# A change to a kernel

A Trainium2 kernel in raw Bass. Each change is traced through the code before it is run; then its result is given, and at the end why.

## The inputs

From the reference program:

~~~python
kernel_name = 'mk_conv_seq_d4_conv_nchw256_r2_3ae6a3'
~~~

The reference program's inputs, by name, type and shape:

~~~text
x: float32 [4, 128, 96, 96]
L0_conv_mag_w: float32 [128, 128]
L0_conv_mag_b: float32 [128]
L0_conv_phase_w: float32 [256, 256]
L0_conv_phase_b: float32 [256]
L0_conv_mag_gamma: float32 [128]
L0_conv_mag_beta: float32 [128]
L0_conv_mag_mean: float32 [128]
L0_conv_mag_var: float32 [128]
L0_conv_phase_gamma: float32 [256]
L0_conv_phase_beta: float32 [256]
L0_conv_phase_mean: float32 [256]
L0_conv_phase_var: float32 [256]
L0_conv_alpha: float32 [1]
L1_conv_cv1_w: float32 [64, 128]
L1_conv_cv1_b: float32 [64]
L1_conv_scale_w: float32 [1, 64, 1, 1]
L1_conv_in_proj_w: float32 [128, 64]
L1_conv_conv_w: float32 [64, 1, 3, 3]
L1_conv_conv_b: float32 [64]
L1_conv_x_proj_w: float32 [4, 10, 64]
L1_conv_dt_w: float32 [4, 64, 8]
L1_conv_dt_b: float32 [4, 64]
L1_conv_A_logs: float32 [256, 1]
L1_conv_Ds: float32 [256]
L1_conv_ln_g: float32 [64]
L1_conv_ln_b: float32 [64]
L1_conv_out_proj_w: float32 [64, 64]
L1_conv_cv2_w: float32 [128, 64]
L1_conv_cv2_b: float32 [128]
L2_conv_cpe1_w: float32 [128, 1, 3, 3]
L2_conv_cpe1_b: float32 [128]
L2_conv_n1_g: float32 [128]
L2_conv_n1_b: float32 [128]
L2_conv_inproj_w: float32 [128, 128]
L2_conv_inproj_b: float32 [128]
L2_conv_actproj_w: float32 [128, 128]
L2_conv_actproj_b: float32 [128]
L2_conv_dwc_w: float32 [128, 1, 3, 3]
L2_conv_dwc_b: float32 [128]
L2_conv_qk_w: float32 [128, 256]
L2_conv_qk_b: float32 [256]
L2_conv_lepe_w: float32 [128, 1, 3, 3]
L2_conv_lepe_b: float32 [128]
L2_conv_outproj_w: float32 [128, 128]
L2_conv_outproj_b: float32 [128]
L2_conv_cpe2_w: float32 [128, 1, 3, 3]
L2_conv_cpe2_b: float32 [128]
L2_conv_n2_g: float32 [128]
L2_conv_n2_b: float32 [128]
L2_conv_fc1_w: float32 [128, 512]
L2_conv_fc1_b: float32 [512]
L2_conv_fc2_w: float32 [512, 128]
L2_conv_fc2_b: float32 [128]
L3_conv_weight: float32 [128, 128, 3, 3]
~~~

## The kernel

This version passes the check below. Parts that the changes do not touch are left out, as marked.

~~~python
from contextlib import ExitStack
import numpy as np
import concourse.bass as bass
from concourse import mybir
F32 = mybir.dt.float32
BF16 = mybir.dt.bfloat16
ACT = mybir.ActivationFunctionType
ALU = mybir.AluOpType
ds = bass.ds
P = 128
CM = 64
ROWS = 8
HALF = ROWS // 2
BANK = 512
# ... lines 15 to 18 left out
TAPS = [(0, 0), (0, -1), (0, 1), (-1, 0), (1, 0), (-1, -1), (-1, 1), (1, -1), (1, 1)]
# ... lines 20 to 26 left out
CHIP_COLS = ["fc1_o", "mag_s", "mag_o", "mag_ns", "mag_no", "ph_s", "ph_o", "ph_ns", "ph_no", "nalpha", "xz_b",
             "in_o", "act_o", "q_b1", "q_nb", "w3_s", "spare", "zero", "one", "eps", "tiny", "Dsum", "root", "root2"]
def tap_column(tap):
    return 3 * (tap[0] + 1) + tap[1] + 1
def pipelined(eng, count, stages):
    deepest = max(lag for lag, _ in stages)
    def step(t, parity, whole):
        for lag, stage in stages:
            if whole or 0 <= t - lag < count:
                stage(t - lag, (parity - lag) % 2)
    start = min(deepest + 1, count)
    pairs = (count - 1 - start) // 2
    for t in range(start):
        step(t, t % 2, False)
    if pairs >= 2:
        with eng.Fori(0, pairs, 1) as k:
            for u in range(2):
                step(2 * k + (start + u), (start + u) % 2, True)
# ... lines 45 to 50 stand in the diff
    N = S * S
    BLK = ROWS * S
    HC = HALF * S
    SP = S + 2
    NT = BLK // P
    REGION = max(SP * SP, 25 * BLK // 2)
    QUARTER = BLK // 4
# ... lines 58 to 60 left out
    def done(i, b):
        return i * NB + (b + (1 + CREDIT))
    def steps(i, b, each, step):
        return i * (NB * each) + (b * each + step)
    def landed(i, b, p):
        return i * (8 * NB) + (b * 8 + (16 - 8 * p))
    ctx = ExitStack()
    with ctx:
# ... lines 69 to 72 left out
        psum = ctx.enter_context(nc.psum_tensor("psum", [P, 8, BANK], F32))
        def pair(bank):
            return psum[:, bank:bank + 2, 0:HC]
        bu_flat = psum[:, 4:6, :].rearrange("p a c -> p (a c)")[:, 0:BLK]
# ... lines 77 to 81 left out
        def flat(k, b):
            return R[k][:, ds(BLK * b, BLK)]
# ... lines 84 to 86 left out
        def tile(n):
            return work[:, n * BLK:(n + 1) * BLK]
        def region_tile(k, n):
            return R[k][:, n * BLK:(n + 1) * BLK]
        def halves(ap):
            return ap.rearrange("p (a c) -> p a c", a=2)
# ... lines 93 to 108 left out
        w_dt = [mat(f"w_dt{n}") for n in range(2)]
        w_B = [mat(f"w_B{n}") for n in range(2)]
        w_C = [mat(f"w_C{n}") for n in range(2)]
# ... lines 112 to 136 left out
        def col(name, n=0, rows=slice(0, P)):
            return cols[rows, at[name] + n:at[name] + n + 1]
        def tap_weight(conv, tap):
            return col("taps", 9 * convs.index(conv) + tap_column(tap))
        def chain_tap(eng, i, conv, n, k, tile_of):
            def stage(b, p):
                tgt = by_row(tile_of(p))
                eng.wait_ge(tap_done[n - 1], tapped(i, b))
                eng.scalar_tensor_tensor(out=tgt, in0=prow(k, b, *TAPS[n]), scalar=tap_weight(conv, TAPS[n]), in1=tgt,
                                         op0=ALU.mult, op1=ALU.add).then_inc(tap_done[n], 1)
# ... lines 147 to 171 left out
        b_act = signal("b_act", "a")
        c_sets = []
# ... lines 174 to 233 left out
        x_stored = [sem(f"x_stored{n}") for n in range(2)]
        x_shifted = [sem(f"x_shifted{n}") for n in range(2)]
        ti_stored = [sem(f"ti_stored{n}") for n in range(2)]
        ti_shifted = [sem(f"ti_shifted{n}") for n in range(2)]
        shift_begun = sem("shift_begun")
        rows_seen = sem("rows_seen")
# ... lines 240 to 263 left out
        def credit(eng, owner):
            for s, o in block_signals:
                if o == owner:
                    eng.sem_inc(s, CREDIT * (4 if s is g_fc1 or s is g_gelu else 1))
            for n, s in enumerate(tap_done):
                if owner == ("a" if n == 0 else "g" if n in TERM_TAPS else "v"):
                    eng.sem_inc(s, CREDIT)
        def all_done(eng, i, *signals):
            eng.wait_ge(ready, 1)
            for s in signals:
                k = 4 if s is g_fc1 or s is g_gelu else 1
                eng.wait_ge(s, i * (NB * k) + (NB + CREDIT) * k)
# ... lines 276 to 318 left out
        for sweep in range(2):
# ... lines 320 to 328 left out
        def is_first(b):
            return isinstance(b, int) and b == 0
        def following(b):
            return b if isinstance(b, int) and b == NB - 1 else b + 1
        def kcs(p):
            return R[3][:, (2 + 2 * p) * BLK:(4 + 2 * p) * BLK].rearrange("p (n c) -> p n c", n=NT)
# ... lines 335 to 348 left out
        def shifted_rows(p):
            return work[:, 6 * BLK + p * REP:6 * BLK + (p + 1) * REP]
# ... lines 351 to 355 left out
        low_pos = [quarter(14 + p) for p in range(2)]
        low_wide = [R[2][:, (16 + 2 * p) * QUARTER:(18 + 2 * p) * QUARTER] for p in range(2)]
        high = [R[2][:, 5 * BLK + p * 9 * S:5 * BLK + (p + 1) * 9 * S].rearrange("p (r w) -> p r w", w=S)
                for p in range(2)]
        hs_pos = [R[2][:, (30 + 4 * p) * QUARTER:(34 + 4 * p) * QUARTER] for p in range(2)]
# ... lines 361 to 366 stand in the diff
        @block.sync
        def _(sp):
            for dst, src in loads:
                sp.dma_start(dst, src).then_inc(setup_loaded, 16)
            sp.wait_ge(setup_vec, 1)
            for dst, src in late_loads:
                sp.dma_start(dst, src).then_inc(late_loaded, 16)
            for p in range(2):
                sp.sem_inc(h_store[p], 16)
            sp.wait_ge(ready, 1)
            def load_x(i):
                def stage(b, p):
                    if isinstance(b, int) and b < 2:
                        if not isinstance(i, int):
                            sp.wait_ge(g_fc1, steps(i - 1, b, 4, 4 * CREDIT + 4))
                    else:
                        if isinstance(b, int) and b == 2:
                            all_done(sp, i - 1, *G_ALL)
                            sp.sem_inc(rows_seen, 1)
                        sp.wait_ge(l0_high, done(i, b - 2))
                    sp.dma_start(x_tile[p], t["x"][ds(i, 1), :, ds(ROWS * b, ROWS), :]
                                 .rearrange("a c h w -> (a c) (h w)")).then_inc(x_in[p], 16)
                return stage
            def store(i):
                def stage(b, p):
                    sp.wait_ge(h_scale, done(i, b))
                    sp.dma_start(out[ds(i, 1), :, ds(ROWS * b, ROWS), :].rearrange("a c h w -> (a c) (h w)"),
                                 tile(p)).then_inc(h_store[p], 16)
                return stage
            def middle(i):
# ... lines 397 to 401 left out
                def stored_rows(b):
                    return ds(ROWS * SP * b, (ROWS + 2 if isinstance(b, int) and b == NB - 1 else ROWS) * SP)
                def fetch_shifted(conv, b, p, landed_sem):
                    for q in range(4):
                        rows = scratch[conv][:, ds(ROWS * SP * b + 2 * SP * q, GROUP)]
                        sp.dma_start(shifted_rows(p)[32 * q:32 * q + 32, :].rearrange("c (j x) -> c j x", j=4),
                                     rows.rearrange("(j c) x -> c j x", j=4)).then_inc(landed_sem, 16)
                def rows_landed(stored, b, p):
                    if is_first(b):
                        sp.wait_ge(stored[p], landed(i, b, p))
                        sp.sem_inc(rows_seen, 1)
                    if not (isinstance(b, int) and b == NB - 1):
                        sp.wait_ge(stored[1 - p], landed(i, b + 1, 1 - p))
                        sp.sem_inc(rows_seen, 1)
                def store_x(b, p):
                    sp.wait_ge(d_out, done(i, b))
                    sp.dma_start(scratch["cpe1"][:, stored_rows(b)], R[0][:, stored_rows(b)]).then_inc(x_stored[p], 16)
                def load_x_shifted(b, p):
                    rows_landed(x_stored, b, p)
                    sp.wait_ge(e1["conv"], done(i, b - 2))
                    fetch_shifted("cpe1", b, p, x_shifted[p])
                def store_ti(b, p):
                    if is_first(b):
                        sp.wait_ge(borders, i * 5 + 3)
                        sp.sem_inc(rows_seen, 1)
                    sp.wait_ge(e2_ti, done(i, b))
                    sp.dma_start(scratch["dwc"][:, stored_rows(b)], R[3][:, stored_rows(b)]).then_inc(ti_stored[p], 16)
                def load_ti_shifted(b, p):
                    rows_landed(ti_stored, b, p)
                    if is_first(b):
                        sp.wait_ge(e1["conv"], done(i, NB - 1))
                        sp.sem_inc(rows_seen, 1)
# ... lines 434 to 438 left out
                def load_shifted(b, p):
                    if is_first(b):
                        sp.wait_ge(e2_conv, done(i, NB - 1))
                        sp.sem_inc(rows_seen, 1)
                    sp.wait_ge(f2_conv, done(i, b - 2))
                    if is_first(b):
                        sp.sem_inc(rows_seen, 1)
                        sp.wait_ge(v_stored, i * (16 * NB) + 16 * NB)
                    fetch_shifted("lepe", b, p, v_shifted[p])
                def load_ch_table(b, p):
                    sp.wait_ge(f2_qc, done(i, b - 2))
# ... lines 450 to 457 stand in the diff
                    load_shifted(b, b)
                all_done(sp, i, f1_kv)
                for b in range(2):
                    load_ch_table(b, b)
                pipelined(sp, NB - 2, [(0, lambda b, p: load_ch_table(b + 2, p)), (0, lambda b, p: load_shifted(b + 2, p))])
            pipelined(sp, NB, [(0, load_x(0))])
            with sp.Fori(0, B - 1, 1) as i:
                middle(i)
                pipelined(sp, NB, [(0, load_x(i + 1)), (1, store(i))])
            middle(B - 1)
            pipelined(sp, NB, [(0, store(B - 1))])
            for p in range(2):
                sp.wait_ge(h_store[p], 16 + B * NB // 2 * 16)
        @block.gpsimd
        def _(g):
            credit(g, "g")
            g.wait_ge(ready, 1)
            def middle(i):
# ... lines 476 to 480 left out
                all_done(g, i - 1, *G_ALL)
                g.sem_inc(image_begun, 1)
                clear_frame(padded(3), last=2)
                def first_sum(b, p):
                    g.wait_ge(b_first, done(i, b))
                    g.wait_ge(b_second, done(i, b))
                    g.wait_ge(b_taps[3], done(i, b - 2))
                    g.tensor_tensor(tile(4 + p), tile(p), tile(2 + p), ALU.add).then_inc(b_taps[0], 1)
                pipelined(g, NB, [(1, first_sum)])
# ... lines 490 to 510 stand in the diff
                pipelined(g, NB, [(0, gate)])
                def add_term(conv, n):
                    def stage(b, p):
                        g.wait_ge(term_done[n], termed(i, b))
                        g.wait_ge(tap_done[n - 1], tapped(i, b))
                        g.tensor_tensor(chain_tile(conv, n, p), chain_tile(conv, n - 1, p), chain_tile(conv, n, p),
                                        ALU.add).then_inc(tap_done[n], 1)
                    return stage
                all_done(g, i, d_mm)
                clear_frame(padded(3))
                clear_frame(padded(1))
                def ksum(b, p):
                    g.wait_ge(ready, 1)
                    g.wait_ge(f1_k, done(i, b))
                    if isinstance(b, int) and b == 0:
                        g.tensor_copy(region_tile(3, 10), tile(p)).then_inc(f1_ksum, 1)
                    else:
                        g.wait_ge(f1_ksum, done(i, b - 1))
                        g.tensor_tensor(region_tile(3, 10), region_tile(3, 10), tile(p), ALU.add).then_inc(f1_ksum, 1)
                pipelined(g, NB, [(3, ksum)])
                def turned(b, p):
                    g.wait_ge(f2_phiz, done(i, b))
                    g.wait_ge(f2_tab[p], landed(i, b, p))
# ... lines 534 to 536 left out
                def ta(b, p):
                    g.wait_ge(f2_lepe, done(i, b))
                    g.tensor_tensor(tile(2 + p), tile(2 + p), flat(2, b), ALU.mult).then_inc(f2_ta, 1)
# ... lines 540 to 547 left out
        def _(a):
# ... lines 549 to 556 left out
            a.activation(col("l1_A1"), col("l1_A1"), ACT.Exp).then_inc(setup_act, 1)
            a.wait_ge(ready, 1)
            def relus(i):
                def stage(b, p):
                    a.wait_ge(l0_mm, done(i, b))
                    a.wait_ge(l0_out, done(i, b - 2))
                    low = psum[:, 2, 0:QUARTER]
                    a.activation(low_pos[p], low, ACT.Relu, bias=col("mag_o"), scale=col("mag_s"))
                    a.activation(low_neg[p], low, ACT.Relu, bias=col("mag_no"), scale=col("mag_ns"))
                    a.activation(halves(hs_pos[p]), pair(0), ACT.Relu, bias=col("ph_o"), scale=col("ph_s"))
                    a.activation(halves(hs_neg[p]), pair(0), ACT.Relu, bias=col("ph_no"), scale=col("ph_ns"))\
                        .then_inc(l0_relu, 1)
                return stage
            def silu_z(i):
                def stage(b, p):
                    a.wait_ge(a_mm, done(i, b))
                    for half, up in ((slice(0, CM), 0), (slice(CM, P), 1)):
                        a.activation(pad_rows(3, b, half, up=up), rows_of(pair(3))[0:CM], ACT.Identity,
                                     bias=col("xz_b", rows=slice(0, CM)))
                    a.activation(halves(flat(1, b)[CM:P]), pair(3)[CM:P], ACT.Silu, bias=col("xz_b", rows=slice(CM, P)))\
                        .then_inc(a_act, 1)
                return stage
            def scale_out(i, bank):
                def stage(b, p):
                    a.wait_ge(h_mm, done(i, b))
                    a.wait_ge(h_store[p], landed(i, b, p))
                    a.activation(halves(tile(p)), pair(bank(p)), ACT.Copy, scale=col("w3_s")).then_inc(h_scale, 1)
                return stage
            def middle(i):
                def silu_u(b, p):
                    a.wait_ge(b_mm, done(i, b))
                    a.activation(halves(flat(2, b)[0:CM]), pair(2 * p)[0:CM], ACT.Silu, bias=col("l1_cb", rows=slice(0, CM)))
                    turned = R[2][CM:P, 0:N].rearrange("p (w h) -> p h w", h=S)[:, ds(ROWS * b, ROWS), :]
                    a.activation(turned.rearrange("p (a r) w -> p a r w", a=2), rows_of(pair(2 * p))[CM:P], ACT.Silu,
                                 bias=col("l1_cb", rows=slice(CM, P))).then_inc(b_act, 1)
                def first_terms(b, p):
                    a.wait_ge(a_act, done(i, following(b)))
                    a.wait_ge(b_taps[0], done(i, b - 2))
                    for n, signal_of in enumerate((b_first, b_second)):
                        a.activation(by_row(tile(2 * n + p)), prow(3, b, *scan_tap(n)), ACT.Copy, scale=col("l1taps", n))\
                            .then_inc(signal_of, 1)
# ... lines 598 to 623 stand in the diff
                    a.activation(by_row(tile(4 + p))[CM:P], y, ACT.Copy).then_inc(d_turned, 1)
                def squares(b, p):
                    a.wait_ge(d_yc, done(i, b))
                    a.wait_ge(d_norm, done(i, b - 2))
                    a.activation(halves(tile(p)), pair(2 * p), ACT.Square).then_inc(d_sq, 1)
                def root(b, p):
                    a.wait_ge(d_var, done(i, b))
                    a.activation(halves(tile(p)), pair(4), ACT.Ln, bias=col("eps")).then_inc(d_log, 1)
                    a.wait_ge(d_log, done(i, b))
                    a.activation(tile(p), tile(p), ACT.Exp, scale=-0.5).then_inc(d_rstd, 1)
                a.preload_act_table_set("natural_log_exp_and_others")
                all_done(a, i, c_sets[1]["y"])
                pipelined(a, NB, [(0, turned), (2, root), (1, squares)])
                def first_tap(conv, k, tile_of, free):
                    def stage(b, p):
                        free(b)
                        a.activation(by_row(tile_of(p)), prow(k, b), ACT.Identity, scale=tap_weight(conv, TAPS[0]),
                                     bias=col(conv + "_b")).then_inc(tap_done[0], 1)
                    return stage
                def terms(conv, k, lag, rows, used):
# ... lines 644 to 646 left out
                    return [(lag, first_tap(conv, k, lambda p: chain_tile(conv, 0, p), free))] +\
                        [(lag, term(conv, n, k, used)) for n in TERM_TAPS]
                def term(conv, n, k, used):
                    def stage(b, p):
                        if n == TERM_TAPS[-1]:
                            a.wait_ge(used, done(i, b - 2))
                        else:
                            a.wait_ge(tap_done[n + 1], tapped(i, b - 2))
                        a.activation(by_row(chain_tile(conv, n, p)), prow(k, b, *TAPS[n]), ACT.Copy,
                                     scale=tap_weight(conv, TAPS[n])).then_inc(term_done[n], 1)
                    return stage
                def squares(b, p):
                    a.wait_ge(e1["yc"], done(i, b))
                    a.wait_ge(e1["tn"], done(i, b - 2))
                    a.activation(halves(tile(2 + p)), pair(2 + 2 * p), ACT.Square).then_inc(e1["sq"], 1)
                def root(b, p):
                    a.wait_ge(e1["var"], done(i, b))
                    a.activation(halves(tile(2 + p)), pair(6), ACT.Ln, bias=col("eps")).then_inc(e1["log"], 1)
                    a.wait_ge(e1["log"], done(i, b))
                    a.activation(tile(2 + p), tile(2 + p), ACT.Exp, scale=-0.5).then_inc(e1["rstd"], 1)
                def cpe1_centre(b, p):
                    a.wait_ge(d_out, done(i, b))
                    a.wait_ge(e1["t"], done(i, b - 2))
                    a.activation(by_row(tile(p)), prow(0, b), ACT.Identity, scale=tap_weight("cpe1", TAPS[0]),
                                 bias=col("cpe1_b")).then_inc(e1["centre"], 1)
# ... lines 672 to 674 left out
                def silu_act(b, p):
                    a.wait_ge(e2_mm, done(i, b))
                    a.activation(halves(flat(2, b)), pair(2), ACT.Silu, bias=col("act_o")).then_inc(e2_act, 1)
# ... lines 678 to 680 left out
                def dwc_centre(b, p):
                    a.wait_ge(e2_ti, done(i, b))
                    a.wait_ge(e2_sum, done(i, b - 2))
                    a.activation(by_row(tile(p)), prow(3, b), ACT.Identity, scale=tap_weight("dwc", TAPS[0]),
                                 bias=col("dwc_b")).then_inc(e2_centre, 1)
                a.wait_ge(borders, i * 5 + 4)
                pipelined(a, NB, [(0, silu_act), (5, dwc_centre), (7, silu_v)])
                def stage(b, p):
                    a.wait_ge(e2_v, done(i, b))
                    a.wait_ge(f1_mm, done(i, b - 2))
                    a.activation(by_row(region_tile(3, p)), prow(0, b), ACT.Copy).then_inc(f1_stage, 1)
                def key_exp(b, p):
# ... lines 693 to 695 left out
                    a.activation(tile(2 + p), tile(p), ACT.Relu, scale=-1.0).then_inc(f1_min, 1)
                    a.wait_ge(f1_min, done(i, b))
                    a.activation(tile(2 + p), tile(2 + p), ACT.Exp, scale=-1.0).then_inc(f1_exp, 1)
# ... lines 699 to 702 left out
                def query_exp(b, p):
# ... lines 704 to 708 left out
                    a.activation(region_tile(3, 8 + p), region_tile(3, 8 + p), ACT.Exp, scale=-1.0).then_inc(f2_exp, 1)
                def reciprocal(b, p):
                    a.wait_ge(f2_den, done(i, b))
                    a.activation(pair(2), pair(2), ACT.Ln, bias=col("tiny")).then_inc(f2_log, 1)
                    a.wait_ge(f2_log, done(i, b))
                    a.activation(pair(2), pair(2), ACT.Exp, scale=-1.0).then_inc(f2_z, 1)
                all_done(a, i, f1_kv)
                a.preload_act_table_set("natural_log_exp_and_others")
                def lepe_centre(b, p):
                    a.wait_ge(f2_lepe, done(i, b - 2))
                    a.activation(by_row(tile(4 + p)), prow(0, b), ACT.Identity, scale=tap_weight("lepe", TAPS[0]),
                                 bias=col("lepe_b")).then_inc(f2_centre, 1)
                pipelined(a, NB, [(0, query_exp), (1, reciprocal), (1, lepe_centre)])
                def g_squares(b, p):
                    a.wait_ge(g_yc, done(i, b))
                    a.wait_ge(g_tn, done(i, b - 2))
                    a.activation(halves(tile(2 + p)), pair(2), ACT.Square).then_inc(g_sq, 1)
                def g_root(b, p):
                    a.preload_act_table_set("natural_log_exp_and_others")
                    a.wait_ge(g_var, done(i, b))
                    a.activation(halves(tile(2 + p)), pair(6), ACT.Ln, bias=col("eps")).then_inc(g_log, 1)
                    a.wait_ge(g_log, done(i, b))
                    a.activation(tile(2 + p), tile(2 + p), ACT.Exp, scale=-0.5).then_inc(g_rstd, 1)
                def gelu(j):
                    def stage(b, p):
                        a.wait_ge(g_fc1, steps(i, b, 4, 4 * CREDIT + j + 1))
                        a.activation(halves(tile(4 + j)), pair(0), ACT.Gelu, bias=col("fc1_o", j)).then_inc(g_gelu, 1)
                    return stage
                def sign(b, p):
                    a.wait_ge(g_x3, done(i, b))
                    a.activation(signs()[:, ds(ROWS * b + 1, ROWS), 1:1 + S],
                                 flat(3, b).rearrange("p (r w) -> p r w", w=S), ACT.Sign).then_inc(g_sign, 1)
                all_done(a, i, f2_lepe, f2_ta)
                tap, first, second = terms("cpe2", 1, 0, f2_t2, g_t)
# ... lines 743 to 753 left out
        def _(pe):
# ... lines 755 to 773 left out
            def product(bank, terms):
                for s in range(2):
                    for n, (weights, moving) in enumerate(terms):
                        last = pe.matmul(psum[:, bank + s, 0:HC], weights[:, :], moving(s),
                                         start=(n == 0), stop=(n == len(terms) - 1))
                return last
            def flat_rows(k, b):
                return lambda s: R[k][:, ds(BLK * b + HC * s, HC)]
# ... lines 782 to 794 left out
            def l0(i):
                def stage(b, p):
                    pe.wait_ge(l0_high, done(i, b))
                    pe.wait_ge(l0_relu, done(i, b - 1))
                    product(0, [(ph_a, lambda s: high[p][:, 1 + HALF * s:1 + HALF * (s + 1), :]),
                                (ph_b, lambda s: high[p][:, HALF * s:HALF * (s + 1), :])])
                    pe.matmul(psum[:, 2, 0:QUARTER], magT[:, :], low_wide[p][:, 0::2], start=True, stop=True)\
                        .then_inc(l0_mm, 1)
                return stage
            def xz(i):
                def stage(b, p):
                    pe.wait_ge(l0_out, done(i, b))
                    pe.wait_ge(a_act, done(i, b - 1))
                    product(3, [(w_xz, image_rows(0, b))]).then_inc(a_mm, 1)
                return stage
            def l3(i, bank, lag):
                def stage(b, p):
                    pe.wait_ge(g_sign, done(i, following(b)))
                    pe.wait_ge(h_scale, done(i, b - lag))
                    for s in range(2):
                        for n, (dh, dw) in enumerate(TAPS):
                            k = tap_column((dh, dw))
                            last = pe.matmul(psum[:, bank(p) + s, 0:HC], w3[:, P * k:P * (k + 1)],
                                             signs()[:, ds(ROWS * b + (1 + dh + HALF * s), HALF), 1 + dw:1 + dw + S],
                                             start=(n == 0), stop=(n == 8))
                    last.then_inc(h_mm, 1)
                return stage
            def middle(i):
                def l1_conv(b, p):
                    pe.wait_ge(b_act, done(i, b - 2))
                    pe.wait_ge(b_taps[3], done(i, b))
# ... lines 826 to 849 stand in the diff
                    pe.wait_ge(d_turned, done(i, b))
                    product(2 * p, [(cen64, static(tile(4 + p)))]).then_inc(d_yc, 1)
                def var(b, p):
                    pe.wait_ge(d_sq, done(i, b))
                    pe.wait_ge(d_log, done(i, b - 1))
                    product(4, [(avg128, static(tile(p)))]).then_inc(d_var, 1)
                def l1_out(b, p):
                    pe.wait_ge(d_gate, done(i, b))
                    pe.wait_ge(d_out, done(i, b - 1))
                    product(6, [(w_l1out, flat_rows(1, b))]).then_inc(d_mm, 1)
                pipelined(pe, NB, [(4, l1_out), (2, var), (1, yc)])
                def convolve(b, p):
                    pe.wait_ge(e1["t"], done(i, b - 1))
                    pe.wait_ge(x_shifted[p], i * (32 * NB) + (b * 32 + (64 - 32 * p)))
                    pe.sem_inc(shift_begun, 1)
                    shifted_taps("cpe1", 0, p, True).then_inc(e1["conv"], 1)
                def centre(b, p):
                    pe.wait_ge(e1["t"], done(i, b))
                    pe.wait_ge(e1["tn"], done(i, b - 2))
                    product(2 + 2 * p, [(cen128, image_rows(1, b))]).then_inc(e1["yc"], 1)
                def var(b, p):
                    pe.wait_ge(e1["sq"], done(i, b))
                    pe.wait_ge(e1["log"], done(i, b - 1))
                    product(6, [(avg128, static(tile(2 + p)))]).then_inc(e1["var"], 1)
                all_done(pe, i, d_norm)
                pipelined(pe, NB, [(3, centre), (4, var), (1, convolve)])
                def in_act(b, p):
# ... lines 877 to 879 left out
                    product(2, [(w_act, flat_rows(2, b))]).then_inc(e2_mm, 1)
                def dwc(b, p):
                    pe.wait_ge(ti_shifted[p], i * (32 * NB) + (b * 32 + (64 - 32 * p)))
                    pe.wait_ge(e2_sum, done(i, b - 2))
                    pe.sem_inc(shift_begun, 1)
# ... lines 885 to 897 left out
                def kv_sum(b, p):
# ... lines 899 to 901 left out
                    pe.sem_inc(f1_sum_begun, 1)
                    turned = kcs(p).rearrange("p n (w c) -> p n w c", w=2)
                    for n in range(NT):
                        first = isinstance(b, int) and b == 0 and n == 0
# ... lines 906 to 920 left out
                    last = pe.matmul(psum[:, 6, 300:301], region_tile(3, 10)[:, P * n:P * (n + 1)], col("one"),
                                     start=(n == 0), stop=(n == NT - 1))
# ... lines 923 to 929 left out
                def query(b, p):
                    pe.wait_ge(f2_phi, done(i, b - 1))
                    product(0, [(w_q, image_rows(0, b))]).then_inc(f2_q, 1)
                def denominator(b, p):
                    pe.wait_ge(f2_phi, done(i, b))
                    pe.wait_ge(f2_phiz, done(i, b - 1))
                    product(2, [(kmean, static(tile(p)))]).then_inc(f2_den, 1)
# ... lines 937 to 945 left out
                def convolve(b, p):
                    pe.wait_ge(v_shifted[p], i * (32 * NB) + (b * 32 + (64 - 32 * p)))
                    pe.sem_inc(shift_begun, 1)
# ... lines 949 to 962 left out
                def up(j):
                    def stage(b, p):
                        if j == 0:
                            pe.wait_ge(g_tn, done(i, b))
                        pe.wait_ge(g_gelu, steps(i, b, 4, 4 * CREDIT + j))
                        product(0, [(fc1[:, P * j:P * (j + 1)], flat_rows(2, b))]).then_inc(g_fc1, 1)
                    return stage
                def down(j):
                    def stage(b, p):
                        if j == 0:
                            pe.wait_ge(g_x3, done(i, b - 1))
                        pe.wait_ge(g_gelu, steps(i, b, 4, 4 * CREDIT + j + 1))
                        for s in range(2):
                            last = pe.matmul(psum[:, 4 + s, 0:HC], fc2[:, P * j:P * (j + 1)], static(tile(4 + j))(s),
                                             start=(j == 0), stop=(j == 3))
                        if j == 3:
                            last.then_inc(g_fc2, 1)
# ... lines 980 to 993 left out
        def _(v):
            credit(v, "v")
            count = [0]
# ... lines 997 to 1061 left out
            v.sem_inc(ready, 1)
            def begin(i, over):
                def split(b, p):
                    xr = x_tile[p].rearrange("p (r w) -> p r w", w=S)
                    pairs = pair_sum[p].rearrange("p (r w) -> p r w", w=S // 2)
# ... lines 1067 to 1069 left out
                    v.wait_ge(x_in[p], landed(i, b, p))
                    v.tensor_tensor(pairs, xr[:, :, 0::2], xr[:, :, 1::2], ALU.add).then_inc(l0_steps, 1)
                    v.wait_ge(l0_steps, steps(i, b, 3, 1))
                    v.tensor_tensor(quads, pairs[:, 0::2, :], pairs[:, 1::2, :], ALU.add).then_inc(l0_steps, 1)
# ... lines 1074 to 1083 left out
                def join(b, p):
# ... lines 1085 to 1088 left out
                    v.scalar_tensor_tensor(out=low_pos[p], in0=low_neg[p], scalar=col("nalpha"), in1=low_pos[p],
                                           op0=ALU.mult, op1=ALU.add).then_inc(l0_join, 1)
                    v.scalar_tensor_tensor(out=hs_pos[p], in0=hs_neg[p], scalar=col("nalpha"), in1=hs_pos[p],
                                           op0=ALU.mult, op1=ALU.add).then_inc(l0_join, 1)
# ... lines 1093 to 1096 left out
                    v.tensor_tensor(prow(0, b).rearrange("p (r e) w -> p r e w", e=2),
                                    hs_pos[p].rearrange("p (r e w) -> p r e w", e=2, w=S),
                                    out_low.rearrange("p (r w) -> p r w", w=S).unsqueeze(2).broadcast_to((P, HALF, 2, S)),
                                    ALU.add).then_inc(l0_out, 1)
                pipelined(v, NB, [(0, split), (2, join)])
            def middle(i):
                def scan_tap_stage(n):
                    def stage(b, p):
                        sofar = by_row(tile(4 + p))
                        v.wait_ge(b_taps[n - 2], done(i, b))
                        if n == 4:
                            v.wait_ge(b_mm, done(i, b - 2))
                        v.scalar_tensor_tensor(out=by_row(tile(6 + p)) if n == 4 else sofar,
                                               in0=prow(3, b, *scan_tap(n)), scalar=col("l1taps", n), in1=sofar,
# ... lines 1111 to 1141 stand in the diff
                                           in1=flat(3, b)[0:CM], op0=ALU.mult, op1=ALU.add).then_inc(d_rows, 1)
                def normalise(b, p):
                    v.wait_ge(d_rstd, done(i, b))
                    v.wait_ge(d_gate, done(i, b - 2))
                    v.tensor_tensor(halves(tile(2 + p)), halves(tile(p)), pair(2 * p), ALU.mult).then_inc(d_norm, 1)
                def residual(b, p):
                    v.wait_ge(d_mm, done(i, b))
                    for s in range(2):
                        x = prow(0, b, rows=HALF, skip=HALF * s)
                        last = v.scalar_tensor_tensor(out=x, in0=pair(6)[:, s].rearrange("p (r w) -> p r w", w=S),
                                                      scalar=col("cv2_b"), in1=x, op0=ALU.add, op1=ALU.add)
                    last.then_inc(d_out, 1)
                all_done(v, i, c_sets[1]["y"])
                pipelined(v, NB, [(5, residual), (3, normalise), (0, rows)])
                def add_taps(b, p):
                    v.wait_ge(side_taps, sided(i, "cpe1", b, 2))
                    v.wait_ge(e1["conv"], done(i, b))
                    v.tensor_tensor(prow(1, b).rearrange("p (a r) w -> p a r w", a=2), by_rows(tile(p)),
                                    rows_of(pair(0)), ALU.add).then_inc(e1["t"], 1)
                def normalise(b, p):
                    v.wait_ge(e1["rstd"], done(i, b))
                    v.tensor_tensor(halves(flat(2, b)), halves(tile(2 + p)), pair(2 + 2 * p), ALU.mult)\
                        .then_inc(e1["tn"], 1)
                def side_tap(conv, k, acc, n, centre):
                    def stage(b, p):
                        if n == 1:
                            v.wait_ge(centre, done(i, b))
                        else:
                            v.wait_ge(side_taps, sided(i, conv, b, 1))
                        v.scalar_tensor_tensor(out=by_row(tile(acc + p)), in0=prow(k, b, *TAPS[n]),
                                               scalar=tap_weight(conv, TAPS[n]), in1=by_row(tile(acc + p)),
                                               op0=ALU.mult, op1=ALU.add).then_inc(side_taps, 1)
# ... lines 1174 to 1177 left out
                def ti(b, p):
                    v.wait_ge(e2_mm, done(i, b))
                    v.tensor_scalar(prow(3, b).rearrange("p (a r) w -> p a r w", a=2), rows_of(pair(0)), col("in_o"),
                                    None, ALU.add).then_inc(e2_ti, 1)
# ... lines 1182 to 1190 left out
                def key_in(b, p):
# ... lines 1192 to 1195 left out
                    v.tensor_tensor(by_tile(tile(p)), token_psum(p)[:, :, 0:P],
                                    kbias[:, :].unsqueeze(1).broadcast_to((P, NT, P)), ALU.add).then_inc(f1_bias, 1)
# ... lines 1198 to 1201 left out
                def key_turned(b, p):
                    v.wait_ge(f1_k, done(i, b))
                    v.wait_ge(f1_tab[p], landed(i, b, p))
# ... lines 1205 to 1225 left out
                def add_taps(b, p):
# ... lines 1227 to 1229 left out
                    v.tensor_tensor(halves(tile(2 + p)), halves(tile(4 + p)), pair(4), ALU.add).then_inc(f2_lepe, 1)
                def query_phi(b, p):
                    v.wait_ge(f2_exp, done(i, b))
                    v.wait_ge(f2_qs, done(i, b - 2))
                    v.scalar_tensor_tensor(out=halves(tile(p)), in0=pair(0), scalar=col("q_b1"),
                                           in1=halves(region_tile(3, 8 + p)), op0=ALU.add, op1=ALU.max).then_inc(f2_phi, 1)
                def weigh(b, p):
                    v.wait_ge(f2_z, done(i, b))
                    v.tensor_tensor(halves(tile(p)), halves(tile(p)), pair(2), ALU.mult).then_inc(f2_phiz, 1)
# ... lines 1239 to 1347 left out
~~~

## The check

Each version is built for the chip and then run in the instruction-level simulator with its race detector on. The run must end, and the outputs must be finite and agree with the reference within bounds. A version can fail by a data race, a semaphore race, a deadlock, NaN or inf, wrong values, a read of memory that it has not written, or a refusal by the build. The simulator fills memory that was never written with NaN and refuses most reads of bytes that still belong to an earlier tile.

## Change 1, to the kernel above

~~~diff
--- before.py
+++ after.py
@@ -45,6 +45,24 @@
         start += 2 * pairs
     for t in range(start, count + deepest):
         step(t, t % 2, False)
+def chained(eng, count, stages):
+    deepest = max(lag for lag, _ in stages)
+    def step(t):
+        for lag, stage in stages:
+            if 0 <= t - lag < 2 * count:
+                stage((t - lag) // count, (t - lag) % count, (t - lag) % 2)
+    for t in range(deepest + 2):
+        step(t)
+    for sweep, (start, stop) in enumerate(((deepest + 2, count), (count + deepest + 2, 2 * count))):
+        pairs = (stop - start) // 2
+        if pairs >= 2:
+            with eng.Fori(0, pairs, 1) as k:
+                for u in range(2):
+                    for lag, stage in stages:
+                        stage(sweep, 2 * k + (start + u - lag - sweep * count), (start + u - lag) % 2)
+            start += 2 * pairs
+        for t in range(start, stop + deepest + (2 if sweep == 0 else 0)):
+            step(t)
 def build(nc, t, out):
     B, _, S, _ = t["x"].shape
     NB = S // ROWS
@@ -361,6 +379,11 @@
         hs_neg = [R[2][:, (38 + 4 * p) * QUARTER:(42 + 4 * p) * QUARTER] for p in range(2)]
         low_neg = [quarter(46 + p) for p in range(2)]
         out_low = R[2][:, 48 * QUARTER:50 * QUARTER]
+        def scanned(eng, i, sweep, key, b, back):
+            if sweep == 1 and isinstance(b, int) and b < back:
+                eng.wait_ge(c_sets[0][key], done(i, NB - back + b))
+            else:
+                eng.wait_ge(c_sets[sweep][key], done(i, b - back))
         def sweep_block(sweep, b):
             return b if sweep == 0 else b * (-1) + (NB - 1)
         block = ctx.enter_context(nc.Block())
@@ -450,8 +473,8 @@
                     sp.wait_ge(f2_qs, done(i, b - 2))
                     sp.dma_start(R[3][:, 2 * p * BLK:(2 * p + 2) * BLK],
                                  t["tab_ch"][ds(b, 1), :, :].rearrange("a p n -> (a p) n")).then_inc(f2_tab[p], 16)
-                pipelined(sp, NB, [(2, load_x_shifted), (0, store_x)])
-                pipelined(sp, NB, [(2, load_ti_shifted), (0, store_ti)])
+                pipelined(sp, NB, [(3, load_x_shifted), (0, store_x)])
+                pipelined(sp, NB, [(3, load_ti_shifted), (0, store_ti)])
                 pipelined(sp, NB, [(0, store_v)])
                 pipelined(sp, NB, [(0, load_tok_table)])
                 for b in range(2):
@@ -490,21 +513,19 @@
                 all_done(g, i - 1, h_mm)
                 g.sem_inc(image_begun, 1)
                 clear_frame(padded(0))
-                for sweep in range(2):
+                def du(sweep, b, p):
                     c = c_sets[sweep]
-                    def du(b, p):
-                        g.wait_ge(c["step"], done(i, b))
-                        g.wait_ge(c["bu"], done(i, b - 2))
-                        g.tensor_tensor(tile(2 + p), tile(p), flat(2, sweep_block(sweep, b)), ALU.mult)\
-                            .then_inc(c["du"], 1)
-                    def add_y(b, p):
-                        y = flat(3, sweep_block(sweep, b))
-                        g.wait_ge(c["hc"], done(i, b))
-                        g.tensor_tensor(y, y, tile(4 + p), ALU.add).then_inc(c["y"], 1)
+                    g.wait_ge(c["step"], done(i, b))
+                    scanned(g, i, sweep, "bu", b, 2)
+                    g.tensor_tensor(tile(2 + p), tile(p), flat(2, sweep_block(sweep, b)), ALU.mult).then_inc(c["du"], 1)
+                def add_y(sweep, b, p):
                     if sweep == 0:
-                        pipelined(g, NB, [(0, du)])
-                    else:
-                        pipelined(g, NB, [(2, add_y), (0, du)])
+                        return
+                    c = c_sets[sweep]
+                    y = flat(3, sweep_block(sweep, b))
+                    g.wait_ge(c["hc"], done(i, b))
+                    g.tensor_tensor(y, y, tile(4 + p), ALU.add).then_inc(c["y"], 1)
+                chained(g, NB, [(2, add_y), (0, du)])
                 def gate(b, p):
                     g.wait_ge(d_norm, done(i, b))
                     g.tensor_tensor(flat(1, b)[0:CM], tile(2 + p)[CM:P], flat(1, b)[CM:P], ALU.mult).then_inc(d_gate, 1)
@@ -598,26 +619,27 @@
                 for p in range(2):
                     a.wait_ge(h_store[p], i * (8 * NB) + 16)
                 pipelined(a, NB, [(0, first_terms), (3, silu_u)])
-                for sweep in range(2):
+                def soft(sweep, b, p):
                     c = c_sets[sweep]
-                    def soft(b, p):
-                        a.wait_ge(c["dt"], done(i, b))
-                        a.wait_ge(c["decay"], done(i, b - 2))
-                        a.wait_ge(c["du"], done(i, b - 2))
-                        if sweep == 1 and is_first(b):
-                            a.wait_ge(c_sets[0]["du"], done(i, NB - 1))
-                        a.activation(halves(tile(p)), pair(2 * p), ACT.Abs, bias=col(f"l1_dtb{sweep}")).then_inc(c["abs"], 1)
-                        a.wait_ge(c["abs"], done(i, b))
-                        a.activation(tile(p), tile(p), ACT.Exp, scale=-1.0).then_inc(c["exp"], 1)
-                        a.activation(pair(2 * p), pair(2 * p), ACT.Relu, bias=col(f"l1_dtb{sweep}")).then_inc(c["relu"], 1)
-                        a.wait_ge(c["exp"], done(i, b))
-                        a.activation(tile(p), tile(p), ACT.Ln, bias=col("one")).then_inc(c["log"], 1)
-                    def decay(b, p):
-                        a.wait_ge(c["step"], done(i, b))
-                        a.wait_ge(c["hc" if sweep == 0 else "y"], done(i, b - 2))
-                        a.activation(tile(4 + p), tile(p), ACT.Exp, scale=col(f"l1_A{sweep}")).then_inc(c["decay"], 1)
-                    a.preload_act_table_set("natural_log_exp_and_others")
-                    pipelined(a, NB, [(2, decay), (0, soft)])
+                    a.wait_ge(c["dt"], done(i, b))
+                    scanned(a, i, sweep, "decay", b, 2)
+                    scanned(a, i, sweep, "du", b, 2)
+                    a.activation(halves(tile(p)), pair(2 * p), ACT.Abs, bias=col(f"l1_dtb{sweep}")).then_inc(c["abs"], 1)
+                    a.wait_ge(c["abs"], done(i, b))
+                    a.activation(tile(p), tile(p), ACT.Exp, scale=-1.0).then_inc(c["exp"], 1)
+                    a.activation(pair(2 * p), pair(2 * p), ACT.Relu, bias=col(f"l1_dtb{sweep}")).then_inc(c["relu"], 1)
+                    a.wait_ge(c["exp"], done(i, b))
+                    a.activation(tile(p), tile(p), ACT.Ln, bias=col("one")).then_inc(c["log"], 1)
+                def decay(sweep, b, p):
+                    c = c_sets[sweep]
+                    a.wait_ge(c["step"], done(i, b))
+                    if sweep == 0 or is_first(b) or (isinstance(b, int) and b == 1):
+                        scanned(a, i, sweep, "hc", b, 2)
+                    else:
+                        a.wait_ge(c["y"], done(i, b - 2))
+                    a.activation(tile(4 + p), tile(p), ACT.Exp, scale=col(f"l1_A{sweep}")).then_inc(c["decay"], 1)
+                a.preload_act_table_set("natural_log_exp_and_others")
+                chained(a, NB, [(2, decay), (0, soft)])
                 def turned(b, p):
                     a.wait_ge(d_yc, done(i, b - 2))
                     y = R[3][CM:P, 0:N].rearrange("p (w h) -> p h w", h=S)[:, ds(ROWS * b, ROWS), :]
@@ -826,24 +848,20 @@
                     product(2 * p, [(dwl1, image_rows(3, b, *scan_tap(5))), (same_half, static(tile(6 + p)))])\
                         .then_inc(b_mm, 1)
                 pipelined(pe, NB, [(3, l1_conv)])
-                for sweep in range(2):
+                def dt(sweep, b, p):
+                    scanned(pe, i, sweep, "step", b, 2)
+                    product(2 * p, [(w_dt[sweep], flat_rows(2, sweep_block(sweep, b)))]).then_inc(c_sets[sweep]["dt"], 1)
+                def bc(sweep, b, p):
                     c = c_sets[sweep]
-                    def dt(b, p):
-                        pe.wait_ge(c["step"], done(i, b - 2))
-                        product(2 * p, [(w_dt[sweep], flat_rows(2, sweep_block(sweep, b)))]).then_inc(c["dt"], 1)
-                    def bc(b, p):
-                        if sweep == 1 and is_first(b):
-                            pe.wait_ge(c_sets[0]["h"], done(i, NB - 1))
-                            pe.wait_ge(c_sets[0]["hc"], done(i, NB - 1))
-                        pe.wait_ge(c["h"], done(i, b - 1))
-                        whole = flat(2, sweep_block(sweep, b))
-                        pe.matmul(bu_flat[:, 0:BANK], w_B[sweep][:, :], whole[:, 0:BANK], start=True, stop=True)
-                        pe.matmul(bu_flat[:, BANK:BLK], w_B[sweep][:, :], whole[:, BANK:BLK], start=True, stop=True)\
-                            .then_inc(c["B"], 1)
-                        pe.wait_ge(c["hc"], done(i, b - 1))
-                        product(6, [(w_C[sweep], flat_rows(2, sweep_block(sweep, b)))]).then_inc(c["C"], 1)
-                    all_done(pe, i, b_act if sweep == 0 else c_sets[0]["step"])
-                    pipelined(pe, NB, [(3, bc), (0, dt)])
+                    scanned(pe, i, sweep, "h", b, 1)
+                    whole = flat(2, sweep_block(sweep, b))
+                    pe.matmul(bu_flat[:, 0:BANK], w_B[sweep][:, :], whole[:, 0:BANK], start=True, stop=True)
+                    pe.matmul(bu_flat[:, BANK:BLK], w_B[sweep][:, :], whole[:, BANK:BLK], start=True, stop=True)\
+                        .then_inc(c["B"], 1)
+                    scanned(pe, i, sweep, "hc", b, 1)
+                    product(6, [(w_C[sweep], flat_rows(2, sweep_block(sweep, b)))]).then_inc(c["C"], 1)
+                all_done(pe, i, b_act)
+                chained(pe, NB, [(3, bc), (0, dt)])
                 def yc(b, p):
                     pe.wait_ge(d_norm, done(i, b - 2))
                     pe.wait_ge(d_rows, done(i, b))
@@ -1111,31 +1129,32 @@
                                                op0=ALU.mult, op1=ALU.add).then_inc(b_taps[n - 1], 1)
                     return stage
                 pipelined(v, NB, [(2, scan_tap_stage(n)) for n in (2, 3, 4)])
-                for sweep in range(2):
+                def step_size(sweep, b, p):
+                    c = c_sets[sweep]
+                    v.wait_ge(c["log"], done(i, b))
+                    v.wait_ge(c["relu"], done(i, b))
+                    v.tensor_tensor(halves(tile(p)), halves(tile(p)), pair(2 * p), ALU.add).then_inc(c["step"], 1)
+                def input_term(sweep, b, p):
+                    c = c_sets[sweep]
+                    v.wait_ge(c["du"], done(i, b))
+                    v.wait_ge(c["B"], done(i, b))
+                    v.tensor_tensor(bu_flat, tile(2 + p), bu_flat, ALU.mult).then_inc(c["bu"], 1)
+                def scan(sweep, b, p):
                     c = c_sets[sweep]
                     edge = BLK - 1 if sweep == 0 else 0
-                    def step_size(b, p):
-                        v.wait_ge(c["log"], done(i, b))
-                        v.wait_ge(c["relu"], done(i, b))
-                        v.tensor_tensor(halves(tile(p)), halves(tile(p)), pair(2 * p), ALU.add).then_inc(c["step"], 1)
-                    def input_term(b, p):
-                        v.wait_ge(c["du"], done(i, b))
-                        v.wait_ge(c["B"], done(i, b))
-                        v.tensor_tensor(bu_flat, tile(2 + p), bu_flat, ALU.mult).then_inc(c["bu"], 1)
-                    def scan(b, p):
-                        v.wait_ge(c["bu"], done(i, b))
-                        v.wait_ge(c["decay"], done(i, b))
-                        first = isinstance(b, int) and b == 0
-                        start = col("zero") if first else tile(7 - p)[:, edge:edge + 1]
-                        way = (lambda ap: ap) if sweep == 0 else (lambda ap: ap[:, ::-1])
-                        v.tensor_tensor_scan(way(tile(6 + p)), way(tile(4 + p)), way(bu_flat), initial=start,
-                                             op0=ALU.mult, op1=ALU.add).then_inc(c["h"], 1)
-                    def outputs(b, p):
-                        v.wait_ge(c["h"], done(i, b))
-                        v.wait_ge(c["C"], done(i, b))
-                        y = flat(3, b) if sweep == 0 else tile(4 + p)
-                        v.tensor_tensor(halves(y), halves(tile(6 + p)), pair(6), ALU.mult).then_inc(c["hc"], 1)
-                    pipelined(v, NB, [(3, input_term), (3, scan), (3, outputs), (1, step_size)])
+                    v.wait_ge(c["bu"], done(i, b))
+                    v.wait_ge(c["decay"], done(i, b))
+                    start = col("zero") if is_first(b) else tile(7 - p)[:, edge:edge + 1]
+                    way = (lambda ap: ap) if sweep == 0 else (lambda ap: ap[:, ::-1])
+                    v.tensor_tensor_scan(way(tile(6 + p)), way(tile(4 + p)), way(bu_flat), initial=start,
+                                         op0=ALU.mult, op1=ALU.add).then_inc(c["h"], 1)
+                def outputs(sweep, b, p):
+                    c = c_sets[sweep]
+                    v.wait_ge(c["h"], done(i, b))
+                    v.wait_ge(c["C"], done(i, b))
+                    y = flat(3, b) if sweep == 0 else tile(4 + p)
+                    v.tensor_tensor(halves(y), halves(tile(6 + p)), pair(6), ALU.mult).then_inc(c["hc"], 1)
+                chained(v, NB, [(3, input_term), (3, scan), (3, outputs), (1, step_size)])
                 def rows(b, p):
                     v.wait_ge(d_yc, done(i, b - 2))
                     v.scalar_tensor_tensor(out=tile(4 + p)[0:CM], in0=flat(2, b)[0:CM], scalar=col("Dsum", rows=slice(0, CM)),
~~~

### Trace

1. Hunks in diff order.
- New `chained`: one software pipeline over both sweeps.
- New `scanned`: for sweep 1 with b < back it waits on `c_sets[0]`, otherwise on the own set at b - back.
- Sync queue: the lag of `load_x_shifted` and `load_ti_shifted` goes from 2 to 3. This touches `x_stored[p]`, `ti_stored[p]`, scratch "cpe1" and "dwc", and the work area from 6*BLK.
- GpSimd: `du` and `add_y` chained, on tiles 2+p and 4+p and flat(3).
- ScalarE: `soft` and `decay` chained, on tiles p and 4+p and banks 0-3.
- - TensorE: `dt` and `bc` chained, on banks 0-3, 4-5 and 6-7; `all_done` on c_sets[0]["step"] is gone.
- VectorE: `step_size`, `input_term`, `scan` and `outputs` chained.

2. Sizes. `bu_flat[:, BANK:BLK]` needs BLK above 512, and `HC` must fit a bank. S itself is set by `B, _, S, _ = t["x"].shape`, and x is [4, 128, 96, 96]. S = 96 gives NB = 12, BLK = 768, HC = 384, and is used for the hand runs. NB even is needed for equal parities, and `landed` (8 * NB per parity at 16 each) assumes it too.

3. Does `chained` visit each block once? VectorE has deepest 3. Steps t = 0..4 are plain. Sweep 0 has start 5, stop 12, pairs 3, so the Fori covers t = 5..10, and the plain tail is t = 11..16. Sweep 1 starts at 17: Fori t = 17..22, tail 23..26. In the second Fori at t = 17 the lag-3 stages have b = 2 and parity 0; at t = 22 they have b = 7. GpSimd and ScalarE have deepest 2: t = 0..3, Fori 4..11, plain 12..15, Fori 16..23, plain 24..25. No gap and no double trip. Symbolic b is always at least 2, so `scanned` with back 2 never needs its special arm inside a Fori.

4. Is there a deadlock at the join? `dt(1,0)` at TensorE t = 12 waits for step 10 of sweep 0, made at VectorE t = 11. VectorE t = 11 needs B of block 8, issued at TensorE t = 11, earlier. `du(1,0)` waits for step(1,0) at VectorE t = 13 and bu(0,10), which VectorE lists before it. `decay(1,0)` at ScalarE t = 14 waits for hc(0,10), from VectorE t = 13. `soft(1,1)` at t = 13 needs decay and du of (0,11), and decay(0,11) is listed before it at the same step. Every edge points backward, so no cycle.

5. Are buffers reused too early at the join?
- Tile 0: `soft(1,0)` waits for decay(0,10) and du(0,10), its last readers.
- Bank pair 0: `dt(1,0)` waits for step(0,10), which read it.
- Tile 2: `du(1,0)` waits for bu(0,10).
- Tile 4: `decay(1,0)` waits for hc(0,10), after scan(0,10). For b = 2 it waits for y(0), whose `add_y` read tile 4.
- Banks 4-5: `bc(1,0)` waits for h(0,11). Banks 6-7: it waits for hc(0,11).
- Tile 6: scan(1,0) sits behind decay(1,0), hence behind hc(0,10), and behind B(1,0), hence behind h(0,11), which read its edge.
- Tile 7: decay(1,1) waits for hc(0,11).
- flat(3, 11): add_y(1,0) waits for hc(1,0), which needs C(1,0), which TensorE issued after waiting for hc(0,11).

The removed `all_done` and `du` NB-1 waits are covered by these.

6. Does the sync queue still count correctly in a middle trip? Within a step the load comes before the store. At t = 6, `load_x_shifted(3)` has p = 1 and waits for `x_stored[0]` at landed(i, 4, 0) = base + 48. Stores 0, 2 and 4 have been issued on that semaphore, and store 6 comes after the load. All three are needed for 48, so only full landing meets it. At t = 13, block 10 waits for store 11: `x_stored[1]` at base + 96, six stores of 16. That is exact. Block 11 at t = 14 waits for none.

7. Does the first trip count correctly? With lag 2, block 0 loaded at t = 2 and stores 0 and 1 had been issued: one per parity. With lag 3 it loads at t = 3, and stores 0, 1 and 2 have been issued. Stores 0 and 2 both carry `.then_inc(x_stored[p], 16)` with p = 0. The `is_first` arm does `sp.wait_ge(stored[p], landed(i, b, p))`, with landed(i, 0, 0) = base + 16. The semaphore can reach base + 32 at this point, so a threshold of base + 16 may be met by increments of store 2, or by a mixture of both.

8. Does something else put store 0 before store 2? `store_x(2)` waits only for `d_out` of block 2, a VectorE signal with no link to store 0's completion. No load and no wait on `x_stored` runs at t = 0..2. Both are DMAs from SP. The Trainium skill's DMA page states that completion is not FIFO per issuing engine, and that two DMAs in flight sharing one semaphore can satisfy a wait before the earlier has fully landed. Issue order therefore does not close it. The time between blocks makes store 0 likely to be finished, but that is timing and not an order.

9. Does a later wait repair it? After the first wait, the same load waits for `x_stored[1]` at base + 16, which counts store 1 only. Then `fetch_shifted` reads scratch "cpe1" from row 0, bytes written by store 0. The further wait `e1["conv"]` at b - 2 concerns the previous contents of the shifted tile. Only at t = 4 does `x_stored[0]` reach base + 32 under a wait, after the fetch is issued. The first wait itself can still be met by increments of store 0 or of store 2, so its ambiguity stands.

10. The "dwc" path is the same: `store_ti(0)` and `store_ti(2)` share `ti_stored[0]` before `load_ti_shifted(0)` waits for base + 16. The added waits for `borders` and `e1["conv"]` do not mention store 0's landing.

11. Weighing. The chained sweeps hold: slots, banks and waits close. The lag change lets two stores be outstanding on one semaphore with a threshold of one store's worth. This is in the program on every schedule, first for cpe1 in image 0. The root is a wait that different increments can meet, so a semaphore race is forecast. The remaining doubt is whether the detector treats same-queue increments as ordered.

Verdict before the run: it fails with a semaphore race (chance of passing: 22 in 100).

### Result

The version failed with a semaphore race.

~~~text
SemaphoreRace: SP (I-172) waits for semaphore $213 x_stored0 >= 16, which can be met by SP (I-158) (incremented it to 16) and also by SP (I-166) (incremented it to 32): on hardware the wait may pass after either.
~~~

## Trying a fix

Step 7 found it: with lag 3, SP issues stores 0 and 2 before block 0's wait `x_stored0 >= 16`, so increments reaching 16 or 32 can meet it. Step 10's dwc line has the same slip. Lag 2 puts store 2 after the wait; those lines are the fault.

~~~diff
--- before.py
+++ after.py
@@ -474,6 +474,6 @@
                     sp.dma_start(R[3][:, 2 * p * BLK:(2 * p + 2) * BLK],
                                  t["tab_ch"][ds(b, 1), :, :].rearrange("a p n -> (a p) n")).then_inc(f2_tab[p], 16)
-                pipelined(sp, NB, [(3, load_x_shifted), (0, store_x)])
-                pipelined(sp, NB, [(3, load_ti_shifted), (0, store_ti)])
+                pipelined(sp, NB, [(2, load_x_shifted), (0, store_x)])
+                pipelined(sp, NB, [(2, load_ti_shifted), (0, store_ti)])
                 pipelined(sp, NB, [(0, store_v)])
                 pipelined(sp, NB, [(0, load_tok_table)])
~~~

At t = 2 the load is listed before the store, so the wait for base + 16 sees only store 0 outstanding on `x_stored[0]` or `ti_stored[0]`, and store 2 is ordered after it. Both lines equal the version that passed, so no count changes there. The chained sweeps stay whole. The remaining risk is a fault at their join that the first message hid; steps 3 to 5 of the trace found none, which weighs clearly towards a pass. Chance of passing: 88 in 100.

The patched version passed the check.

The pass confirms that the first wait at lag 2 closes the race and that no second fault in the chained sweeps was hidden; the patched version was not run on a chip. The patch cures the fault. It gives up the extra step of lag between stores and shifted loads on both paths. The `ti_stored` line was not tested alone, so its need is not proven by a run. No other printed place needs the same mending.

## Why change 1 failed

The deciding rule is in the Trainium skill's DMA page: two DMAs in flight on one semaphore can fill a count before the first has landed, and issue order does not order completion. Before the change, the first load's wait was listed before the second store on the same parity was issued, and an increment ordered after the wait cannot meet it.

On a chip the first wait could therefore pass before store 0 has fully landed. That was not run on a chip.

The trace in hindsight. The forecast was right, by the real cause. Steps 7 and 8 decided it, and they hold. The result settles the doubt in step 11: the detector does not take same-queue DMA increments as ordered. Step 10's second fault, on `ti_stored[0]`, was not reached by the first run; the patched version removes it by the lag of 2. Step 2's S = 96 is read off the shape of x, and the run numbers in steps 3 to 6 depend on it; the fault does not. The patched version's pass is consistent with steps 3 to 5, since the patch leaves the chained sweeps alone.

To carry over. When a change deepens the lag between DMA stores and their reader, count the stores already issued on each parity's semaphore at the reader's first wait. A threshold below that total is safe if each store it does not count is ordered after the wait, or after the landing of the stores that it counts. A wait between those stores gives that order, and so does the shorter lag; a threshold that counts every store issued, or a semaphore of its own for each store in flight, also removes the doubt.
